# Reordered step schedule, earlier inverse-row loads, and separate staging for the last task's final row sets

A Trainium2 kernel in raw Bass, reviewed for correctness before it was run.

## The reference

~~~python
import numpy as np
import jax
import jax.numpy as jnp
def _softmax(x, axis=-1):
    return jax.nn.softmax(x, axis=axis)
def _gelu(x):
    return jax.nn.gelu(x, approximate=True)
def _silu(x):
    return jax.nn.silu(x)
def _sigmoid(x):
    return jax.nn.sigmoid(x)
def _layernorm(x, axis=-1, eps=1e-05):
    m = jnp.mean(x, axis=axis, keepdims=True)
    v = jnp.var(x, axis=axis, keepdims=True)
    return (x - m) / jnp.sqrt(v + eps)
def _scatter_add(tgt, idx, src, axis=0):
    return tgt.at[idx].add(src)
def _segment_sum(src, seg, n):
    return jax.ops.segment_sum(src, seg, n)
kernel_name = 'mk_conv_seq_d2_conv_nhwc768_r2_0c302d'
def setup_inputs(seed: int=0):
    np.random.seed(seed)
    _w = jnp.asarray
    def _rec_inputs():
        import jax
        import jax.numpy as jnp
        _gk = jax.random.key(seed)
        x = -2.692e-05 + 0.9999 * jax.random.normal(jax.random.fold_in(_gk, 1), (4, 45, 90, 384), jnp.float32)
        return x
    x = _rec_inputs()
    def _L0_conv_setup():
        import jax, jax.numpy as jnp
        import numpy as np
        NUM_BLOCKS = 8
        BLOCK = 48
        FACTOR = 1
        LAM = 0.01
        FRAC = 1.0
        SCALE = 0.02
        def _softshrink(v, lam):
            return jnp.where(v > lam, v - lam, jnp.where(v < -lam, v + lam, 0.0))
        key = jax.random.key(seed)
        k1, k2, k3, k4, k5 = jax.random.split(key, 5)
        B, H, W, C = (4, 45, 90, 384)
        x = jax.random.normal(k1, (B, H, W, C), jnp.float32)
        w1 = SCALE * jax.random.normal(k2, (2, NUM_BLOCKS, BLOCK, BLOCK * FACTOR), jnp.float32)
        b1 = SCALE * jax.random.normal(k3, (2, NUM_BLOCKS, BLOCK * FACTOR), jnp.float32)
        w2 = SCALE * jax.random.normal(k4, (2, NUM_BLOCKS, BLOCK * FACTOR, BLOCK), jnp.float32)
        b2 = SCALE * jax.random.normal(k5, (2, NUM_BLOCKS, BLOCK), jnp.float32)
        return {'x': x, 'w1': w1, 'b1': b1, 'w2': w2, 'b2': b2}
    _L0_conv_all = _L0_conv_setup()
    _L0_conv_in = {k: v for k, v in _L0_conv_all.items() if k in ('w1', 'b1', 'w2', 'b2')}
    del _L0_conv_all
    def _L1_conv_setup():
        import jax, jax.numpy as jnp
        import numpy as np
        NUM_BLOCKS = 8
        SPARSITY = 0.01
        HARD_FRAC = 1.0
        HSF = 1
        SCALE = 0.02
        def _softshrink(v, lam):
            return jnp.sign(v) * jnp.maximum(jnp.abs(v) - lam, 0.0)
        key = jax.random.key(seed)
        ks = jax.random.split(key, 5)
        B, H, W, C = (4, 45, 90, 384)
        nb, bs = (NUM_BLOCKS, C // NUM_BLOCKS)
        x = jax.random.normal(ks[0], (B, H, W, C), jnp.float32)
        w1 = SCALE * jax.random.normal(ks[1], (2, nb, bs, bs * HSF), jnp.float32)
        b1 = SCALE * jax.random.normal(ks[2], (2, nb, bs * HSF), jnp.float32)
        w2 = SCALE * jax.random.normal(ks[3], (2, nb, bs * HSF, bs), jnp.float32)
        b2 = SCALE * jax.random.normal(ks[4], (2, nb, bs), jnp.float32)
        return {'x': x, 'w1': w1, 'b1': b1, 'w2': w2, 'b2': b2}
    _L1_conv_all = _L1_conv_setup()
    _L1_conv_in = {k: v for k, v in _L1_conv_all.items() if k in ('w1', 'b1', 'w2', 'b2')}
    del _L1_conv_all
    return {'x': x, 'L0_conv_w1': _L0_conv_in['w1'], 'L0_conv_b1': _L0_conv_in['b1'], 'L0_conv_w2': _L0_conv_in['w2'], 'L0_conv_b2': _L0_conv_in['b2'], 'L1_conv_w1': _L1_conv_in['w1'], 'L1_conv_b1': _L1_conv_in['b1'], 'L1_conv_w2': _L1_conv_in['w2'], 'L1_conv_b2': _L1_conv_in['b2']}
def reference(x, L0_conv_w1, L0_conv_b1, L0_conv_w2, L0_conv_b2, L1_conv_w1, L1_conv_b1, L1_conv_w2, L1_conv_b2):
    import jax
    import jax.numpy as jnp
    def _L0_conv_ref(x, w1, b1, w2, b2):
        import jax, jax.numpy as jnp
        import numpy as np
        NUM_BLOCKS = 8
        BLOCK = 48
        FACTOR = 1
        LAM = 0.01
        FRAC = 1.0
        SCALE = 0.02
        def _softshrink(v, lam):
            return jnp.where(v > lam, v - lam, jnp.where(v < -lam, v + lam, 0.0))
        B, H, W, C = x.shape
        xf = x.astype(jnp.float32)
        f = jnp.fft.fft2(xf, axes=(1, 2), norm='ortho')
        Xh = f.real - f.imag
        Wf = W // 2 + 1
        Xh = Xh[:, :, :Wf, :].reshape(B, H, Wf, NUM_BLOCKS, BLOCK)
        total = H // 2 + 1
        kept = int(total * FRAC)
        lo, hi = (total - kept, min(total + kept, H))
        Xk = Xh[:, lo:hi, :kept]
        o1 = jax.nn.relu(jnp.einsum('bhwni,nio->bhwno', Xk, w1[0]) + b1[0])
        o2 = jnp.einsum('bhwni,nio->bhwno', o1, w2[0]) + b2[0]
        spec = jnp.zeros((B, H, Wf, NUM_BLOCKS, BLOCK), jnp.float32)
        spec = spec.at[:, lo:hi, :kept].set(_softshrink(o2, LAM))
        spec = spec.reshape(B, H, Wf, C).astype(jnp.complex64)
        y = jnp.fft.ifft2(spec, s=(H, W), axes=(1, 2), norm='ortho').real
        return y.astype(x.dtype) + x
    def _L1_conv_ref(x, w1, b1, w2, b2):
        import jax, jax.numpy as jnp
        import numpy as np
        NUM_BLOCKS = 8
        SPARSITY = 0.01
        HARD_FRAC = 1.0
        HSF = 1
        SCALE = 0.02
        def _softshrink(v, lam):
            return jnp.sign(v) * jnp.maximum(jnp.abs(v) - lam, 0.0)
        bias = x
        B, H, W, C = x.shape
        nb, bs = (NUM_BLOCKS, C // NUM_BLOCKS)
        Wh = W // 2 + 1
        xf = jnp.fft.rfft2(x.astype(jnp.float32), axes=(1, 2), norm='ortho')
        xf = xf.reshape(B, H, Wh, nb, bs)
        total_modes = H // 2 + 1
        kept_modes = int(total_modes * HARD_FRAC)
        r0 = total_modes - kept_modes
        r1 = min(total_modes + kept_modes, H)
        c1 = min(kept_modes, Wh)
        xs = xf[:, r0:r1, :c1]
        xr, xi = (jnp.real(xs), jnp.imag(xs))
        mm = lambda a, w: jnp.einsum('bhwni,nio->bhwno', a, w)
        o1r = jax.nn.relu(mm(xr, w1[0]) - mm(xi, w1[1]) + b1[0])
        o1i = jax.nn.relu(mm(xi, w1[0]) + mm(xr, w1[1]) + b1[1])
        o2r = _softshrink(mm(o1r, w2[0]) - mm(o1i, w2[1]) + b2[0], SPARSITY)
        o2i = _softshrink(mm(o1i, w2[0]) + mm(o1r, w2[1]) + b2[1], SPARSITY)
        z = jnp.zeros((B, H, Wh, nb, bs), jnp.complex64)
        z = z.at[:, r0:r1, :c1].set((o2r + 1j * o2i).astype(jnp.complex64))
        y = jnp.fft.irfft2(z.reshape(B, H, Wh, C), s=(H, W), axes=(1, 2), norm='ortho')
        return y.astype(x.dtype) + bias
    def _gn(v, G=32, eps=1e-05):
        B_, H_, W_, C_ = v.shape
        g = v.reshape(B_, H_, W_, G, C_ // G)
        m = jnp.mean(g, axis=(1, 2, 4), keepdims=True)
        s = jnp.var(g, axis=(1, 2, 4), keepdims=True)
        return ((g - m) / jnp.sqrt(s + eps)).reshape(v.shape)
    def _ln_c(v, eps=1e-06):
        m = jnp.mean(v, axis=-1, keepdims=True)
        s = jnp.var(v, axis=-1, keepdims=True)
        return (v - m) / jnp.sqrt(s + eps)
    def _ln_t(v, eps=1e-05):
        m = jnp.mean(v, axis=-1, keepdims=True)
        s = jnp.var(v, axis=-1, keepdims=True)
        return (v - m) / jnp.sqrt(s + eps)
    def _to_tokens(v):
        B_, H_, W_, C_ = v.shape
        return v.reshape(B_, H_ * W_, C_)
    def _from_tokens(t, like):
        return t.reshape(like.shape)
    x = _L0_conv_ref(x, L0_conv_w1, L0_conv_b1, L0_conv_w2, L0_conv_b2)
    x = _L1_conv_ref(x, L1_conv_w1, L1_conv_b1, L1_conv_w2, L1_conv_b2)
    return x
_drawn_inputs = setup_inputs
def setup_inputs(seed=0):
    import zlib
    import numpy as np
    out = dict(_drawn_inputs(seed))
    spreads = {}
    factors = {'L0_conv_w1': 8.0,
     'L0_conv_b1': 8.0,
     'L0_conv_w2': 8.0,
     'L0_conv_b2': 8.0,
     'L1_conv_w1': 4.64,
     'L1_conv_b1': 8.0,
     'L1_conv_w2': 3.845,
     'L1_conv_b2': 3.753}
    for name, (base, spread) in spreads.items():
        noise = np.random.default_rng([zlib.crc32(name.encode()), seed]).standard_normal(out[name].shape)
        drawn = base * np.exp(spread * noise) if base else spread * noise
        out[name] = jnp.asarray(drawn.astype(out[name].dtype))
    for name, factor in factors.items():
        out[name] = (out[name] * factor).astype(out[name].dtype)
    return out
~~~

## The kernel before

This version passed the check below.

~~~python
from contextlib import ExitStack
import numpy as np
import concourse.bass as bass
from concourse import mybir
F32 = mybir.dt.float32
ALU = mybir.AluOpType
ACT = mybir.ActivationFunctionType
B, H, W, C = 4, 45, 90, 384
KW, KWP = 23, 24
BS, NBLK = 48, 8
LAM = 0.01
HALVES = 2
HC = C // HALVES
TASKS = B * HALVES
STEP = 4
STEPS = -(-KW // STEP)
NSTEPS = TASKS * STEPS
GROUPS = -(-H // 4)
XCH = 8
NXC = -(-H // XCH)
IMGS, FS, BT, JR = 3, 4, 3, 3
LAST_POOL = (1, 4, 7, 10)
JSETS = [(0, 3), (3, 6), (6, 9), (9, 11), (11, 12)]
KH = [0] + [k for j in range(1, H // 2 + 1) for k in (j, H - j)]
def constants():
    norm = 1 / np.sqrt(H * W)
    w, kw, h, kh = np.arange(W), np.arange(KWP), np.arange(H), np.array(KH)
    parts = {}
    def put(name, rows, *at):
        full = np.zeros((128, rows.shape[1]))
        for a in at or (0,):
            full[a:a + rows.shape[0]] = rows
        parts[name] = full
    aw = 2 * np.pi * (np.outer(w, kw) % W) / W
    live = kw < KW
    put("w_fwd", np.concatenate([np.cos(aw) * live, -np.sin(aw) * live, np.zeros((W, 64 - 2 * KWP))], 1))
    ah = 2 * np.pi * (np.outer(h, kh) % H) / H
    co, si = np.cos(ah) * norm, np.sin(ah) * norm
    put("h_fwd", np.stack([np.concatenate([co, -si], 1), np.concatenate([si, co], 1)], 1).reshape(2 * H, 2 * H))
    put("h_inv_re", -np.concatenate([co.T, si.T], 1), 0, 64)
    put("h_inv_im", -np.concatenate([-si.T, co.T], 1), 0, 64)
    weight = np.where(kw == 0, 1.0, 2.0)[:KW, None]
    ai = aw.T[:KW]
    rows = np.stack([np.cos(ai) * weight, -np.sin(ai) * weight], 1).reshape(2 * KW, W)
    put("w_inv", np.concatenate([rows, np.zeros((2 * KW, 128 - W))], 1), 0, 64)
    put("ident", np.eye(128))
    sign = np.ones((128, 1))
    sign[BS:2 * BS] = -1
    put("sign", sign)
    lam = np.zeros((128, 1))
    lam[[BS, 64 + BS]] = LAM
    put("lam", lam)
    at, where = 0, {}
    for name, a in parts.items():
        where[name] = (at, a.shape[1])
        at += a.shape[1]
    return np.concatenate(list(parts.values()), 1).astype(np.float32), where
WCOLS = {"w10": HALVES * 2 * 64, "w20": HALVES * 2 * 64, "w1": 2 * HALVES * 2 * (2 * BS + 1), "w21": NBLK * 2 * BS,
         "bias0": HALVES * 2, "bias1": NBLK}
def weights(l0_w1, l0_b1, l0_w2, l0_b2, l1_w1, l1_b1, l1_w2, l1_b2):
    w = {n: np.zeros((128, m), np.float32) for n, m in WCOLS.items()}
    w10, w20 = w["w10"].reshape(128, HALVES, 2, 64), w["w20"].reshape(128, HALVES, 2, 64)
    w1, w21 = w["w1"].reshape(128, 2, HALVES * 2, 2 * BS + 1), w["w21"].reshape(128, NBLK, 2 * BS)
    bias0 = w["bias0"].reshape(128, HALVES, 2)
    bias0[:], w["bias1"][:] = 1.0, 1.0
    for n in range(NBLK):
        f, q, ab = n // 4, n // 2 % 2, n % 2
        w10[64 * ab:64 * ab + BS, f, q, 0:BS] = l0_w1[0, n]
        w20[64 * q:64 * q + BS, f, ab, 0:BS] = l0_w2[0, n]
        w20[64 * q + BS, f, ab, 0:BS] = l0_b2[0, n]
        bias0[64 * q:64 * q + BS, f, ab] = l0_b1[0, n]
        for i in range(2):
            w21[2 * BS, n, i * BS:(i + 1) * BS] = l1_b2[i, n]
            w["bias1"][i * BS:(i + 1) * BS, n] = l1_b1[i, n]
            for o in range(2):
                w1[64 * ab:64 * ab + BS, i, n // 2, o * BS:(o + 1) * BS] = l1_w1[i ^ o, n]
                w21[i * BS:(i + 1) * BS, n, o * BS:(o + 1) * BS] = l1_w2[i ^ o, n]
    return np.concatenate(list(w.values()), 1)
def kws(g):
    return min(STEP, KW - STEP * (g % STEPS))
def schedule():
    order = [("fwd", 0, g) for g in range(GROUPS)]
    order += [("load", 0), ("load", 1), ("a", 0), ("x", 0)]
    fwd, inv = [[] for _ in range(NSTEPS + 2)], [[] for _ in range(NSTEPS + 2)]
    for s in range(NSTEPS):
        t, i = divmod(s, STEPS)
        if 1 <= i < 4 and t + 1 < TASKS:
            fwd[s] = [("fwd", t + 1, 4 * (i - 1) + k) for k in range(4)]
        if i >= 3 and 0 < t < TASKS - 1:
            inv[s] = [("inv", t - 1, 3 * (i - 3) + k) for k in range(3)]
        if i == 0 and t > 1:
            inv[s] = [("inv", t - 2, 9 + k) for k in range(3)]
    held = [("inv", TASKS - 2, g) for g in range(GROUPS)]
    for s, n in ((NSTEPS - 2, 2), (NSTEPS - 1, 2), (NSTEPS, 3)):
        inv[s], held = held[:n], held[n:]
    for s in range(NSTEPS + 2):
        t, i = divmod(s, STEPS)
        if s + 2 < NSTEPS:
            order.append(("load", s + 2))
        if 0 < s <= NSTEPS:
            order.append(("c1", s - 1))
        order += inv[s][0:1]
        if s > 1:
            order.append(("e", s - 2))
        order += inv[s][1:2]
        if s < NSTEPS:
            order.append(("c0", s))
        if 0 < s <= NSTEPS:
            order.append(("d1", s - 1))
        if s < NSTEPS:
            order.append(("d0", s))
        if s < 3:
            order.append(("x", 2 * s + 1))
        order += fwd[s][0:2]
        if s + 1 < NSTEPS:
            order.append(("a", s + 1))
        if i == 2 and 0 < t < TASKS:
            order += [("rows", t - 1, j) for j in range(JR)]
        order += fwd[s][2:4]
        if s < 2:
            order.append(("x", 2 * s + 2))
        if 0 < s <= NSTEPS:
            order.append(("t", s - 1))
        order += inv[s][2:3]
    order += held
    order += [("rows", TASKS - 1, j) for j in range(JR)]
    order += [("inv", TASKS - 1, g) for g in range(GROUPS)]
    return order
def spectral_layers(nc, x, wts, const, out, where):
    ctx = ExitStack()
    with ctx:
        sb = lambda name, shape: ctx.enter_context(nc.sbuf_tensor(name, shape, F32))
        sem = lambda name: ctx.enter_context(nc.semaphore(name))
        scr_f = [nc.dram_tensor(f"scr_f{t}", (H, 2, KWP, HC), F32, kind="Internal").ap() for t in range(TASKS)]
        scr_i = [nc.dram_tensor(f"scr_i{t}", (KWP, 2, H, HC), F32, kind="Internal").ap() for t in range(TASKS)]
        img = [sb(f"img{k}", [128, H, HC]) for k in range(IMGS)]
        cst = sb("cst", [128, const.shape[1]])
        K = {n: cst[:, a:a + m] for n, (a, m) in where.items()}
        wt = sb("wt", [128, sum(WCOLS.values())])
        at, V = 0, {}
        for n, m in WCOLS.items():
            V[n] = wt[:, at:at + m]
            at += m
        w10 = [V["w10"].rearrange("p (f q o) -> p f q o", f=HALVES, q=2), sb("w10_neg", [128, HALVES, 2, 64])]
        w20 = V["w20"].rearrange("p (f q o) -> p f q o", f=HALVES, q=2)
        w1 = V["w1"].rearrange("p (r n o) -> p r n o", r=2, n=HALVES * 2)
        w21 = V["w21"].rearrange("p (n o) -> p n o", n=NBLK)
        bias0, bias1 = V["bias0"].rearrange("p (f q) -> p f q", f=HALVES), V["bias1"]
        fs = [sb(f"fs{k}", [128, 2 * HC]) for k in range(FS)]
        bt = [sb(f"bt{k}", [128, STEP * HC + 16]) for k in range(BT)]
        xs = [sb(f"xs{k}", [128, 2, STEP, 2 * H]) for k in range(2)]
        o10 = sb("o10", [128, 2, STEP * H])
        p0 = sb("p0", [128, 2, STEP * H])
        ev = sb("ev", [128, 2, H])
        nt = [sb(f"nt{k}", [128, 2, STEP, 64]) for k in range(2)]
        o11 = sb("o11", [128, 4, STEP, 64])
        p1 = sb("p1", [128, 2, 2 * HC])
        ns = sb("ns", [128, 2, 4, 2, BS])
        et = [sb(f"et{k}", [128, STEP, HC]) for k in range(2)]
        jr = [sb(f"jr{k}", [128, 3, 2 * HC]) for k in range(JR)]
        ps = ctx.enter_context(nc.psum_tensor("ps", [128, 8, 512], F32))
        P0, P1, P2, P3 = 0, 2, 4, 6
        c_ld = sem("const_loaded")
        w_ld = sem("weights_loaded")
        y_last = sem("y_of_last_task_stored")
        i_act, i_pool = sem("last_inv_copied_act"), sem("last_inv_added_pool")
        w_ok = sem("weights_ready")
        pads = sem("pads_cleared")
        x_clr = [sem(f"x{k}_spare_rows_cleared") for k in range(IMGS)]
        x_odd = sem("x0_odd_chunks_spare_rows_cleared")
        j_clr = sem("inverse_rows_spare_cleared")
        x_ld = [[sem(f"x{k}_{c}_loaded") for c in range(NXC)] for k in range(IMGS)]
        x_first = [[sem(f"x{k}_{c}_first_loaded") for c in range(NXC)] for k in range(2)]
        y_st = [[sem(f"y{k}_{c}_stored") for c in range(NXC)] for k in range(IMGS)]
        f_mm, f_cp = sem("fwd_product"), sem("fwd_copied")
        f_st = [sem(f"f{k}_stored") for k in range(FS)]
        b_ld = [sem(f"b{k}_loaded") for k in range(BT)]
        a_mm, a_act, a_dve = sem("a_product"), sem("a_copied_act"), sem("a_copied_dve")
        c0_mm, c0_act, c0_dve = sem("c0_product"), sem("c0_relu_act"), sem("c0_relu_dve")
        d0_mm, d0_p, d0_ss, d0_ev, d0_sym, re_ok = (sem("d0_product"), sem("d0_clipped"), sem("d0_shrunk"), sem("d0_kw0_shrunk"),
                                                  sem("d0_kw0_even"), sem("re_added"))
        c1_mm, c1_act, c1_dve = sem("c1_product"), sem("c1_relu_act"), sem("c1_relu_dve")
        d1_mm, d1_p, d1_ss = sem("d1_product"), sem("d1_clipped"), sem("d1_shrunk")
        t_mm, t_add = sem("t_product"), sem("t_added")
        e_mm, e_act, e_dve = sem("e_product"), sem("e_copied_act"), sem("e_copied_dve")
        e_st = [sem(f"e{k}_stored") for k in range(2)]
        j_ld = [sem(f"j{k}_loaded") for k in range(JR)]
        i_mm, i_add = sem("inv_product"), sem("inv_added")
        order = schedule()
        NT = NSTEPS
        jset = {g: j for j, (a, b) in enumerate(JSETS) for g in range(a, b)}
        def bank_of(t, j):
            n = t * len(JSETS) + j
            return n % JR, n // JR
        def set_dmas(j):
            return 1 if JSETS[j][0] == GROUPS - 1 else 2
        def rows_landed(t, j):
            k, _ = bank_of(t, j)
            n = t * len(JSETS) + j
            return sum(16 * set_dmas(m % len(JSETS)) for m in range(k, n + 1, JR))
        def f_dmas(g):
            return 1 if g == GROUPS - 1 else 2
        def f_stored(t, g):
            n = t * GROUPS + g
            return sum(16 * f_dmas(m % GROUPS) for m in range(n % FS, n + 1, FS))
        def hrows(g):
            return 4 * g, min(4 * g + 4, H)
        def x_loaded(t, c):
            k, used = t % IMGS, t // IMGS
            if k < 2:
                return (x_ld[k][c], 16 * used) if used else (x_first[k][c], 16)
            return x_ld[k][c], 16 * (used + 1)
        def last_added(g):
            if g in LAST_POOL:
                return i_pool, LAST_POOL.index(g) + 1
            return i_add, (TASKS - 1) * GROUPS + len([m for m in range(g + 1) if m not in LAST_POOL])
        def block_no(t, n):
            return 4 * (t % HALVES) + n
        block = ctx.enter_context(nc.Block())
        @block.sync
        def _(sp):
            sp.dma_start(cst[:, :], const).then_inc(c_ld, 16)
            for kind, *what in order:
                if kind == "fwd":
                    t, g = what
                    n, (h0, h1) = t * GROUPS + g, hrows(g)
                    k = n % FS
                    sp.wait_ge(f_cp, n + 1)
                    for r in range(f_dmas(g)):
                        a, b = h0 + 2 * r, min(h0 + 2 * r + 2, h1)
                        sp.dma_start(scr_f[t][a:b].rearrange("h e k c -> (e k) h c"),
                                     fs[k][64 * r:64 * r + 2 * KWP, 0:(b - a) * HC].rearrange("q (h c) -> q h c", c=HC)).then_inc(f_st[k], 16)
                if kind == "load":
                    s, = what
                    t, i = divmod(s, STEPS)
                    if i == 0:
                        for g in range(GROUPS - FS, GROUPS):
                            sp.wait_ge(f_st[(t * GROUPS + g) % FS], f_stored(t, g))
                    if s < BT:
                        sp.wait_ge(pads, 1 + s)
                    if s >= BT:
                        sp.wait_ge(a_mm, 2 * (s - BT + 1))
                    rows = scr_f[t].rearrange("h e k c -> (h e) k c")[:, STEP * i:STEP * i + kws(s), :]
                    sp.dma_start(bt[s % BT][0:2 * H, 0:kws(s) * HC].rearrange("p (k c) -> p k c", c=HC), rows).then_inc(b_ld[s % BT], 16)
                if kind == "e":
                    s, = what
                    t, i = divmod(s, STEPS)
                    sp.wait_ge(e_act, s + 1)
                    sp.wait_ge(e_dve, s + 1)
                    sp.dma_start(scr_i[t][STEP * i:STEP * i + STEP].rearrange("k e h c -> (e h) k c"),
                                 et[s % 2][0:2 * H, :, :]).then_inc(e_st[s % 2], 16)
                if kind == "rows" or (kind == "inv" and what[1] in (2, 5)):
                    t, j = what if kind == "rows" else (what[0], jset[what[1]] + JR)
                    k, used = bank_of(t, j)
                    if j == 0:
                        for e in range(2):
                            sp.wait_ge(e_st[(t * STEPS + STEPS - 1 - e) % 2], 16 * ((t * STEPS + STEPS - 1 - e) // 2 + 1))
                    if not used:
                        sp.wait_ge(j_clr, j + 1)
                    if used:
                        m = t * len(JSETS) + j - JR
                        sp.wait_ge(i_mm, m // len(JSETS) * GROUPS + JSETS[m % len(JSETS)][1])
                    g0, g1 = JSETS[j]
                    rows = scr_i[t].rearrange("k e h c -> (k e) h c")
                    if g0 == GROUPS - 1:
                        sp.dma_start(jr[k][0:2 * KWP, 0, 0:HC], rows[:, 4 * g0, :]).then_inc(j_ld[k], 16)
                    else:
                        four = rows[:, 4 * g0:4 * g1, :].rearrange("q (g r s) c -> q g r (s c)", r=2, s=2)
                        for r in range(2):
                            sp.dma_start(jr[k][64 * r:64 * r + 2 * KWP, 0:g1 - g0, :], four[:, :, r, :]).then_inc(j_ld[k], 16)
                if kind == "inv" and what[0] == TASKS - 1:
                    g, (h0, h1), (b, f) = what[1], hrows(what[1]), divmod(TASKS - 1, HALVES)
                    sp.wait_ge(*last_added(g))
                    sp.dma_start(out[b, h0:h1, :, f * HC:(f + 1) * HC].rearrange("h w c -> w h c"), img[(TASKS - 1) % IMGS][0:W, h0:h1, :]).then_inc(y_last, 16)
            sp.wait_ge(y_last, 16 * GROUPS)
        @block.gpsimd
        def _(pool):
            for c in range(1, NXC, 2):
                nc.gpsimd.memset(img[0][64:128, c * XCH:min(c * XCH + XCH, H), :], 0.0).then_inc(x_odd, 1)
            pool.wait_ge(x_odd, NXC // 2)
            for t in bt:
                nc.gpsimd.memset(t[:], 0.0).then_inc(pads, 1)
            for t in (o11, *nt, ns):
                nc.gpsimd.memset(t[:], 0.0).then_inc(pads, 1)
            pool.wait_ge(pads, 7)
            for k in (1, 2):
                nc.gpsimd.memset(img[k][64:128, :, :], 0.0).then_inc(x_clr[k], 1)
                pool.wait_ge(x_clr[k], 1)
            def refill(t, c):
                k, t1 = t % IMGS, t + IMGS
                if t1 < TASKS:
                    r0, r1 = c * XCH, min(c * XCH + XCH, H)
                    b, f = divmod(t1, HALVES)
                    pool.wait_ge(y_st[k][c], 16 * (t // IMGS + 1))
                    pool.dma_start(img[k][0:W, r0:r1, :], x[b, r0:r1, :, f * HC:(f + 1) * HC].rearrange("h w c -> w h c")).then_inc(x_ld[k][c], 16)
            for kind, *what in order:
                if kind == "d0":
                    s, = what
                    pool.wait_ge(a_act, s + 1)
                    pool.wait_ge(a_dve, s + 1)
                    pool.wait_ge(d0_ss, 2 * s + 2)
                    pool.wait_ge(d0_sym, 2 * (s // STEPS + 1))
                    re = xs[s % 2][:, :, 0:kws(s), 0:H]
                    nc.gpsimd.tensor_tensor(re, re, nt[s % 2][:, :, 0:kws(s), 0:H], ALU.subtract).then_inc(re_ok, 1)
                    if s < NXC:
                        r0, r1 = s * XCH, min(s * XCH + XCH, H)
                        pool.dma_start(img[2][0:W, r0:r1, :], x[1, r0:r1, :, 0:HC].rearrange("h w c -> w h c")).then_inc(x_ld[2][s], 16)
                if kind == "inv" and what[0] < TASKS - 1 and (what[1] % 2 == 1 or what[1] == GROUPS - 1):
                    t, g = what
                    c, k, (b, f) = g // 2, t % IMGS, divmod(t, HALVES)
                    r0, r1 = c * XCH, min(c * XCH + XCH, H)
                    pool.wait_ge(i_add, t * GROUPS + g + 1)
                    pool.dma_start(out[b, r0:r1, :, f * HC:(f + 1) * HC].rearrange("h w c -> w h c"), img[k][0:W, r0:r1, :]).then_inc(y_st[k][c], 16)
                    if c > 0:
                        refill(t, c - 1)
                if kind == "inv" and what[0] == TASKS - 1 and what[1] in LAST_POOL:
                    t, g = what
                    n, (h0, h1) = LAST_POOL.index(g), hrows(g)
                    pool.wait_ge(i_act, n + 1)
                    y = img[t % IMGS][0:W, h0:h1, :].rearrange("p (r s) c -> p r (s c)", r=2)
                    nc.gpsimd.tensor_tensor(y, p1[0:W], y, ALU.add).then_inc(i_pool, 1)
                if kind == "load" and what[0] % STEPS == 3 and what[0] // STEPS >= 2:
                    refill(what[0] // STEPS - 2, NXC - 1)
            for t in range(TASKS - IMGS, TASKS - 1):
                for c in range(NXC):
                    pool.wait_ge(y_st[t % IMGS][c], 16 * (t // IMGS + 1))
        @block.scalar
        def _(act):
            for c in range(NXC):
                r0, r1 = c * XCH, min(c * XCH + XCH, H)
                act.wait_ge(x_odd if c % 2 else x_clr[0], c // 2 + 1)
                act.dma_start(img[0][0:W, r0:r1, :], x[0, r0:r1, :, 0:HC].rearrange("h w c -> w h c")).then_inc(x_first[0][c], 16)
            act.dma_start(wt[:, :], wts).then_inc(w_ld, 16)
            for kind, *what in order:
                if kind == "fwd" and what[0] > 0:
                    t, g = what
                    n, (h0, h1) = t * GROUPS + g, hrows(g)
                    k, rows, cols = n % FS, (112, 2 * KWP)[g == GROUPS - 1], min(2, h1 - h0) * HC
                    if n >= FS:
                        act.wait_ge(f_st[k], f_stored((n - FS) // GROUPS, (n - FS) % GROUPS))
                    act.wait_ge(f_mm, n + 1)
                    nc.scalar.activation(fs[k][0:rows, 0:cols], ps[0:rows, P3 + g % 2, 0:cols], ACT.Copy).then_inc(f_cp, 1)
                if kind == "x":
                    c, = what
                    r0, r1 = c * XCH, min(c * XCH + XCH, H)
                    act.wait_ge(x_clr[1], 1)
                    act.dma_start(img[1][0:W, r0:r1, :], x[0, r0:r1, :, HC:2 * HC].rearrange("h w c -> w h c")).then_inc(x_first[1][c], 16)
                if kind == "a":
                    s, = what
                    act.wait_ge(a_mm, 2 * s + 1)
                    nc.scalar.activation(xs[s % 2][:, 0, 0:kws(s), :], ps[:, P0, 0:kws(s) * 2 * H].rearrange("p (k m) -> p k m", m=2 * H), ACT.Copy).then_inc(a_act, 1)
                if kind == "c0":
                    s, = what
                    if s == 0:
                        act.wait_ge(w_ld, 16)
                    act.wait_ge(c0_mm, s + 1)
                    nc.scalar.activation(o10[:, 0, 0:kws(s) * H], ps[:, P1, 0:kws(s) * H], ACT.Relu,
                                         bias=bias0[:, s // STEPS % HALVES, 0:1]).then_inc(c0_act, 1)
                if kind == "d0":
                    s, = what
                    act.wait_ge(d0_mm, s + 1)
                    nc.scalar.activation(p0[:, :, 0:kws(s) * H], ps[:, P1:P1 + 2, 0:kws(s) * H], ACT.Relu).then_inc(d0_p, 1)
                if kind == "c1":
                    s, = what
                    n = kws(s) * H
                    for q in range(2):
                        b = block_no(s // STEPS, 2 * q)
                        act.wait_ge(c1_mm, 2 * s + 2)
                        nc.scalar.activation(o11[0:2 * BS + 1, 2 * q, 0:kws(s), 0:H],
                                             ps[0:2 * BS + 1, P2, q * STEP * H:q * STEP * H + n].rearrange("p (k m) -> p k m", m=H), ACT.Relu, bias=bias1[0:2 * BS + 1, b:b + 1]).then_inc(c1_act, 1)
                if kind == "d1":
                    s, = what
                    for p in range(2):
                        rows = 64 + H if 2 * p + 2 <= kws(s) else H
                        act.wait_ge(d1_mm, 2 * s + p + 1)
                        nc.scalar.activation(p1[0:rows, p, :], ps[0:rows, P2 + p, 0:2 * HC], ACT.Relu).then_inc(d1_p, 1)
                if kind == "e":
                    s, = what
                    if s >= 2:
                        act.wait_ge(e_st[s % 2], 16 * (s // 2))
                    act.wait_ge(e_mm, s + 1)
                    nc.scalar.activation(et[s % 2][0:2 * H, 0::2, :], ps[0:2 * H, P0, 0:2 * HC].rearrange("p (k c) -> p k c", c=HC), ACT.Copy).then_inc(e_act, 1)
                if kind == "inv" and what[0] == TASKS - 1 and what[1] in LAST_POOL:
                    t, g = what
                    n, B0 = LAST_POOL.index(g), 2 * (g % 4)
                    act.wait_ge(i_mm, t * GROUPS + g + 1)
                    act.wait_ge(d1_ss, 2 * NT)
                    if n > 0:
                        act.wait_ge(i_pool, n)
                    nc.scalar.activation(p1[0:W], ps[0:W, B0:B0 + 2, 0:2 * HC], ACT.Copy).then_inc(i_act, 1)
        @block.vector
        def _(dve):
            for c in range(0, NXC, 2):
                nc.vector.memset(img[0][64:128, c * XCH:min(c * XCH + XCH, H), :], 0.0).then_inc(x_clr[0], 1)
            for t in jr:
                nc.vector.memset(t[:], 0.0).then_inc(j_clr, 1)
            for kind, *what in order:
                if kind == "fwd" and what[0] == 0:
                    t, g = what
                    h0, h1 = hrows(g)
                    k, rows, cols = g % FS, (112, 2 * KWP)[g == GROUPS - 1], min(2, h1 - h0) * HC
                    if g >= FS:
                        dve.wait_ge(f_st[k], f_stored(0, g - FS))
                    dve.wait_ge(f_mm, g + 1)
                    nc.vector.tensor_copy(fs[k][0:rows, 0:cols], ps[0:rows, P3 + g % 2, 0:cols]).then_inc(f_cp, 1)
                if kind == "load" and what[0] == 0:
                    dve.wait_ge(c_ld, 16)
                    dve.wait_ge(w_ld, 16)
                    nc.vector.tensor_scalar(w10[1][:], w10[0], -1.0, None, ALU.mult).then_inc(w_ok, 1)
                    v = w20[:, :, :, 0:BS].rearrange("p f n o -> p (f n) o")
                    nc.vector.tensor_scalar(v, v, K["lam"], 0.5, ALU.add, ALU.mult).then_inc(w_ok, 1)
                    v = w1[0:112, 1, :, 0:BS]
                    nc.vector.tensor_scalar(v, v, -1.0, None, ALU.mult).then_inc(w_ok, 1)
                    v = w21[0:2 * BS, :, 0:BS]
                    nc.vector.tensor_scalar(v, v, K["sign"][0:2 * BS, :], None, ALU.mult).then_inc(w_ok, 1)
                    v = w21[2 * BS:2 * BS + 1, :, :]
                    nc.vector.tensor_scalar(v, v, LAM, None, ALU.add).then_inc(w_ok, 1)
                    dve.wait_ge(w_ok, 5)
                if kind == "a":
                    s, = what
                    dve.wait_ge(a_mm, 2 * s + 2)
                    nc.vector.tensor_copy(xs[s % 2][:, 1, 0:kws(s), :], ps[:, P0 + 1, 0:kws(s) * 2 * H].rearrange("p (k m) -> p k m", m=2 * H)).then_inc(a_dve, 1)
                if kind == "c0":
                    s, = what
                    dve.wait_ge(c0_mm, s + 1)
                    nc.vector.tensor_scalar(o10[:, 1, 0:kws(s) * H], ps[:, P1 + 1, 0:kws(s) * H],
                                            bias0[:, s // STEPS % HALVES, 1:2], 0.0, ALU.add, ALU.max).then_inc(c0_dve, 1)
                if kind == "d0":
                    s, = what
                    n, t0, even = kws(s), nt[s % 2], s % STEPS == 0
                    dve.wait_ge(d0_p, s + 1)
                    for q in range(2):
                        if even:
                            nc.vector.scalar_tensor_tensor(out=ev[:, q, :], in0=p0[:, q, 0:H], scalar=LAM, in1=ps[:, P1 + q, 0:H],
                                                           op0=ALU.min, op1=ALU.subtract).then_inc(d0_ev, 1)
                        k0 = int(even)
                        nc.vector.scalar_tensor_tensor(out=t0[:, q, k0:n, 0:H], in0=p0[:, q, k0 * H:n * H].rearrange("p (k m) -> p k m", m=H), scalar=LAM,
                                                       in1=ps[:, P1 + q, k0 * H:n * H].rearrange("p (k m) -> p k m", m=H),
                                                       op0=ALU.min, op1=ALU.subtract).then_inc(d0_ss, 1)
                    if even:
                        dve.wait_ge(d0_ev, 2 * (s // STEPS + 1))
                        one, two = (ev[:, :, k:H:2].unsqueeze(3).to_broadcast([128, 2, H // 2, 2]) for k in (1, 2))
                        nc.vector.tensor_tensor(t0[:, :, 0, 1:H].rearrange("p q (j r) -> p q j r", r=2), one, two, ALU.add).then_inc(d0_sym, 1)
                        nc.vector.tensor_tensor(t0[:, :, 0, 0:1], ev[:, :, 0:1], ev[:, :, 0:1], ALU.add).then_inc(d0_sym, 1)
                if kind == "c1":
                    s, = what
                    n = kws(s) * H
                    for q in range(2):
                        b = block_no(s // STEPS, 2 * q + 1)
                        dve.wait_ge(c1_mm, 2 * s + 2)
                        nc.vector.tensor_scalar(o11[0:2 * BS + 1, 2 * q + 1, 0:kws(s), 0:H],
                                                ps[0:2 * BS + 1, P2 + 1, q * STEP * H:q * STEP * H + n].rearrange("p (k m) -> p k m", m=H),
                                                bias1[0:2 * BS + 1, b:b + 1], 0.0, ALU.add, ALU.max).then_inc(c1_dve, 1)
                if kind == "d1":
                    s, = what
                    for p in range(2):
                        rows = 64 + H if 2 * p + 2 <= kws(s) else H
                        dve.wait_ge(d1_p, 2 * s + p + 1)
                        nc.vector.scalar_tensor_tensor(out=ns[0:rows, p].rearrange("p n r c -> p (n r c)"), in0=p1[0:rows, p, :], scalar=2 * LAM,
                                                       in1=ps[0:rows, P2 + p, 0:2 * HC], op0=ALU.min, op1=ALU.subtract).then_inc(d1_ss, 1)
                if kind == "t":
                    s, = what
                    dve.wait_ge(t_mm, s + 1)
                    for p in range(2):
                        rows = 64 + H if 2 * p + 2 <= kws(s) else H
                        v = ns[0:rows, p, :, 0, :]
                        nc.vector.tensor_tensor(v, ps[0:rows, P1, 256 * p:256 * p + 256].rearrange("p (n c) -> p n c", c=64)[:, :, 0:BS], v, ALU.add).then_inc(t_add, 1)
                if kind == "e":
                    s, = what
                    n = kws(s) // 2
                    if s >= 2:
                        dve.wait_ge(e_st[s % 2], 16 * (s // 2))
                    dve.wait_ge(e_mm, s + 1)
                    nc.vector.tensor_copy(et[s % 2][0:2 * H, 1:2 * n:2, :], ps[0:2 * H, P0 + 1, 0:n * HC].rearrange("p (k c) -> p k c", c=HC)).then_inc(e_dve, 1)
                if kind == "inv" and (what[0] < TASKS - 1 or what[1] not in LAST_POOL):
                    t, g = what
                    h0, h1 = hrows(g)
                    B0 = P3 if t < TASKS - 1 else 2 * (g % 4)
                    dve.wait_ge(i_mm, t * GROUPS + g + 1)
                    y = img[t % IMGS][0:W, h0:h1, :]
                    if h1 - h0 == 4:
                        y, p = y.rearrange("p (r s) c -> p r (s c)", r=2), ps[0:W, B0:B0 + 2, 0:2 * HC]
                    else:
                        y, p = y.rearrange("p h c -> p (h c)"), ps[0:W, B0, 0:HC]
                    nc.vector.tensor_tensor(y, p, y, ALU.add).then_inc(i_add, 1)
        @block.tensor
        def _(pe):
            mm = nc.tensor.matmul
            pe.wait_ge(c_ld, 16)
            tenant = [[], []]
            def vacate(bank):
                for sem_, n in tenant[bank]:
                    pe.wait_ge(sem_, n)
            for kind, *what in order:
                if kind == "fwd":
                    t, g = what
                    h0, h1 = hrows(g)
                    if g % 2 == 0:
                        pe.wait_ge(*x_loaded(t, g // 2))
                    vacate(g % 2)
                    for r in range(f_dmas(g)):
                        a, b = h0 + 2 * r, min(h0 + 2 * r + 2, h1)
                        last = mm(ps[64 * r:64 * r + 64, P3 + g % 2, 0:(b - a) * HC], K["w_fwd"],
                                  img[t % IMGS][:, a:b, :].rearrange("p h c -> p (h c)"), start=True, stop=True)
                    last.then_inc(f_mm, 1)
                    tenant[g % 2] = [(f_cp, t * GROUPS + g + 1)]
                if kind == "inv":
                    t, g = what
                    j = jset[g]
                    k, _ = bank_of(t, j)
                    if g == JSETS[j][0]:
                        pe.wait_ge(j_ld[k], rows_landed(t, j))
                    at = g - JSETS[j][0]
                    if t < TASKS - 1:
                        B0 = P3
                        vacate(0)
                        vacate(1)
                    else:
                        B0 = 2 * (g % 4)
                        if g < 4:
                            pe.wait_ge(i_add, t * GROUPS)
                            pe.wait_ge(t_add, 2 * NT)
                            pe.wait_ge(d0_ss, 2 * NT)
                            pe.wait_ge(e_act, NT)
                            pe.wait_ge(e_dve, NT)
                        elif g - 4 in LAST_POOL:
                            pe.wait_ge(i_act, LAST_POOL.index(g - 4) + 1)
                        else:
                            pe.wait_ge(*last_added(g - 4))
                    h0, h1 = hrows(g)
                    for r in range((h1 - h0 + 1) // 2):
                        n = min(2, h1 - h0 - 2 * r) * HC
                        last = mm(ps[:, B0 + r, 0:n], K["w_inv"][64 * r:64 * r + 64, :], jr[k][64 * r:64 * r + 64, at, 0:n], start=True, stop=True)
                    last.then_inc(i_mm, 1)
                    tenant[0] = tenant[1] = [(i_add, t * GROUPS + g + 1)]
                if kind == "a":
                    s, = what
                    if s >= 3:
                        pe.wait_ge(e_act, s - 2)
                        pe.wait_ge(e_dve, s - 2)
                    pe.wait_ge(b_ld[s % BT], 16 * (s // BT + 1))
                    for q in range(2):
                        for k in range(kws(s)):
                            for ab in range(2):
                                at = k * HC + (2 * q + ab) * BS
                                last = mm(ps[64 * ab:64 * ab + 64, P0 + q, k * 2 * H:(k + 1) * 2 * H], bt[s % BT][:, at:at + 64],
                                          K["h_fwd"], start=True, stop=True)
                        last.then_inc(a_mm, 1)
                if kind == "c0":
                    s, = what
                    n, f, xt = kws(s) * H, s // STEPS % HALVES, xs[s % 2]
                    if s == 0:
                        pe.wait_ge(w_ok, 5)
                    pe.wait_ge(a_act, s + 1)
                    pe.wait_ge(a_dve, s + 1)
                    if s > 0:
                        pe.wait_ge(d0_ss, 2 * s)
                    if s > 1:
                        pe.wait_ge(t_add, 2 * s - 2)
                    for im in range(2):
                        for ab in range(2):
                            for q in range(2):
                                k = slice(64 * ab, 64 * ab + 64)
                                last = mm(ps[64 * q:64 * q + 64, P1 + ab, 0:n], w10[im][k, f, q, :], xt[k, q, 0:kws(s), im * H:(im + 1) * H],
                                          start=im == 0, stop=im == 1)
                    last.then_inc(c0_mm, 1)
                if kind == "d0":
                    s, = what
                    n, f = kws(s) * H, s // STEPS % HALVES
                    pe.wait_ge(c0_act, s + 1)
                    pe.wait_ge(c0_dve, s + 1)
                    for q in range(2):
                        for ab in range(2):
                            k = slice(64 * q, 64 * q + 64)
                            last = mm(ps[64 * ab:64 * ab + 64, P1 + q, 0:n], w20[k, f, ab, :], o10[k, ab, 0:n], start=True, stop=True)
                    last.then_inc(d0_mm, 1)
                if kind == "c1":
                    s, = what
                    n, f, xt = kws(s) * H, s // STEPS % HALVES, xs[s % 2]
                    pe.wait_ge(re_ok, s + 1)
                    if s > 0:
                        pe.wait_ge(d1_ss, 2 * s)
                    for q in range(2):
                        for im in range(2):
                            for ab in range(2):
                                k = slice(64 * ab, 64 * ab + 64)
                                last = mm(ps[0:2 * BS + 1, P2 + ab, q * STEP * H:q * STEP * H + n], w1[k, im, 2 * f + q, :],
                                          xt[k, q, 0:kws(s), im * H:(im + 1) * H], start=im == 0, stop=im == 1)
                        last.then_inc(c1_mm, 1)
                if kind == "d1":
                    s, = what
                    if s == 0:
                        pe.wait_ge(pads, 7)
                    pe.wait_ge(c1_act, 2 * s + 2)
                    pe.wait_ge(c1_dve, 2 * s + 2)
                    for p in range(2):
                        kw = min(2, kws(s) - 2 * p)
                        rows = 64 + H if kw == 2 else H
                        for b in range(4):
                            last = mm(ps[0:rows, P2 + p, b * 2 * BS:(b + 1) * 2 * BS],
                                      o11[:, b, 2 * p:2 * p + kw, :].rearrange("p k m -> p (k m)")[:, 0:rows],
                                      w21[:, block_no(s // STEPS, b), :], start=True, stop=True)
                        last.then_inc(d1_mm, 1)
                if kind == "t":
                    s, = what
                    pe.wait_ge(d1_ss, 2 * s + 2)
                    if s + 1 < NT:
                        pe.wait_ge(d0_ss, 2 * s + 4)
                    for p in range(2):
                        kw = min(2, kws(s) - 2 * p)
                        rows = 64 + H if kw == 2 else H
                        for q in range(2):
                            last = nc.tensor.transpose(ps[0:rows, P1, 256 * p + 128 * q:256 * p + 128 * q + 128],
                                                       nt[s % 2][:, q, 2 * p:2 * p + kw, :].rearrange("p k m -> p (k m)")[:, 0:rows], K["ident"])
                    last.then_inc(t_mm, 1)
                if kind == "e":
                    s, = what
                    if s + 2 < NT:
                        pe.wait_ge(a_act, s + 3)
                        pe.wait_ge(a_dve, s + 3)
                    pe.wait_ge(t_add, 2 * s + 2)
                    for p in range(2):
                        for im in range(2):
                            for r in range(min(2, kws(s) - 2 * p)):
                                k = slice(64 * r, 64 * r + 64)
                                last = mm(ps[0:2 * H, P0 + r, p * HC:(p + 1) * HC], K[("h_inv_re", "h_inv_im")[im]][k, :],
                                          ns[k, p, :, im, :], start=im == 0, stop=im == 1)
                    last.then_inc(e_mm, 1)
            pe.wait_ge(*last_added(GROUPS - 1))
            pe.wait_ge(i_pool, len(LAST_POOL))
    return nc
def kernel(**inputs):
    import concourse.bacc as bacc
    from concourse.bass_utils import run_bass_kernel_spmd
    nc = bacc.Bacc("TRN2", target_bir_lowering=False, num_devices=1)
    const, where = constants()
    arrays, args = {}, []
    arrays["x"] = np.ascontiguousarray(inputs["x"])
    arrays["weights"] = weights(*(np.asarray(inputs[f"L{l}_conv_{n}"]) for l in range(2) for n in ("w1", "b1", "w2", "b2")))
    arrays["const"] = const
    for name, a in arrays.items():
        args.append(nc.dram_tensor(name, a.shape, mybir.dt.from_np(a.dtype), kind="ExternalInput").ap())
    out = nc.dram_tensor("y", (B, H, W, C), F32, kind="ExternalOutput").ap()
    spectral_layers(nc, *args, out, where)
    r = run_bass_kernel_spmd(nc, [arrays], core_ids=[0])
    return r.results[0]["y"]
~~~

## The change

The change shortens stalls around the inverse transform. In steps that follow a full batch of three inverse groups, the `e` stage is issued ahead of `c1`, so its products and copies fill the time the previous inverse addition needs. The inverse rows of a finished task are fetched one step earlier. For the last task all five row sets are fetched up front, with sets 3 and 4 placed in the idle `bt` buffers and signalled by their own semaphores `j_tail`.

~~~diff
--- before.py
+++ after.py
@@ -96,14 +96,12 @@
     for s in range(NSTEPS + 2):
         t, i = divmod(s, STEPS)
         if s + 2 < NSTEPS:
             order.append(("load", s + 2))
-        if 0 < s <= NSTEPS:
-            order.append(("c1", s - 1))
-        order += inv[s][0:1]
-        if s > 1:
-            order.append(("e", s - 2))
-        order += inv[s][1:2]
+        c1 = [("c1", s - 1)] if 0 < s <= NSTEPS else []
+        e = [("e", s - 2)] if s > 1 else []
+        first, second = (e, c1) if s > 0 and len(inv[s - 1]) == 3 else (c1, e)
+        order += first + inv[s][0:1] + second + inv[s][1:2]
         if s < NSTEPS:
             order.append(("c0", s))
         if 0 < s <= NSTEPS:
             order.append(("d1", s - 1))
@@ -113,18 +111,18 @@
             order.append(("x", 2 * s + 1))
         order += fwd[s][0:2]
         if s + 1 < NSTEPS:
             order.append(("a", s + 1))
-        if i == 2 and 0 < t < TASKS:
+        if i == 1 and 0 < t < TASKS:
             order += [("rows", t - 1, j) for j in range(JR)]
         order += fwd[s][2:4]
         if s < 2:
             order.append(("x", 2 * s + 2))
         if 0 < s <= NSTEPS:
             order.append(("t", s - 1))
         order += inv[s][2:3]
     order += held
-    order += [("rows", TASKS - 1, j) for j in range(JR)]
+    order += [("rows", TASKS - 1, j) for j in range(len(JSETS))]
     order += [("inv", TASKS - 1, g) for g in range(GROUPS)]
     return order
 def spectral_layers(nc, x, wts, const, out, where):
     ctx = ExitStack()
@@ -184,8 +182,9 @@
         t_mm, t_add = sem("t_product"), sem("t_added")
         e_mm, e_act, e_dve = sem("e_product"), sem("e_copied_act"), sem("e_copied_dve")
         e_st = [sem(f"e{k}_stored") for k in range(2)]
         j_ld = [sem(f"j{k}_loaded") for k in range(JR)]
+        j_tail = [sem(f"last_set{j}_loaded") for j in range(JR, len(JSETS))]
         i_mm, i_add = sem("inv_product"), sem("inv_added")
         order = schedule()
         NT = NSTEPS
         jset = {g: j for j, (a, b) in enumerate(JSETS) for g in range(a, b)}
@@ -197,8 +196,12 @@
         def rows_landed(t, j):
             k, _ = bank_of(t, j)
             n = t * len(JSETS) + j
             return sum(16 * set_dmas(m % len(JSETS)) for m in range(k, n + 1, JR))
+        def set_rows(t, j):
+            if t == TASKS - 1 and j >= JR:
+                return bt[j - JR][:, 0:(JSETS[j][1] - JSETS[j][0]) * 2 * HC].rearrange("p (g c) -> p g c", c=2 * HC)
+            return jr[bank_of(t, j)[0]]
         def f_dmas(g):
             return 1 if g == GROUPS - 1 else 2
         def f_stored(t, g):
             n = t * GROUPS + g
@@ -248,27 +251,30 @@
                     sp.wait_ge(e_act, s + 1)
                     sp.wait_ge(e_dve, s + 1)
                     sp.dma_start(scr_i[t][STEP * i:STEP * i + STEP].rearrange("k e h c -> (e h) k c"),
                                  et[s % 2][0:2 * H, :, :]).then_inc(e_st[s % 2], 16)
-                if kind == "rows" or (kind == "inv" and what[1] in (2, 5)):
+                if kind == "rows" or (kind == "inv" and what[0] < TASKS - 1 and what[1] in (2, 5)):
                     t, j = what if kind == "rows" else (what[0], jset[what[1]] + JR)
                     k, used = bank_of(t, j)
+                    landed = j_tail[j - JR] if t == TASKS - 1 and j >= JR else j_ld[k]
                     if j == 0:
                         for e in range(2):
                             sp.wait_ge(e_st[(t * STEPS + STEPS - 1 - e) % 2], 16 * ((t * STEPS + STEPS - 1 - e) // 2 + 1))
                     if not used:
                         sp.wait_ge(j_clr, j + 1)
-                    if used:
+                    if t == TASKS - 1 and j >= JR:
+                        sp.wait_ge(a_mm, 2 * NT)
+                    elif used:
                         m = t * len(JSETS) + j - JR
                         sp.wait_ge(i_mm, m // len(JSETS) * GROUPS + JSETS[m % len(JSETS)][1])
                     g0, g1 = JSETS[j]
                     rows = scr_i[t].rearrange("k e h c -> (k e) h c")
                     if g0 == GROUPS - 1:
-                        sp.dma_start(jr[k][0:2 * KWP, 0, 0:HC], rows[:, 4 * g0, :]).then_inc(j_ld[k], 16)
+                        sp.dma_start(set_rows(t, j)[0:2 * KWP, 0, 0:HC], rows[:, 4 * g0, :]).then_inc(landed, 16)
                     else:
                         four = rows[:, 4 * g0:4 * g1, :].rearrange("q (g r s) c -> q g r (s c)", r=2, s=2)
                         for r in range(2):
-                            sp.dma_start(jr[k][64 * r:64 * r + 2 * KWP, 0:g1 - g0, :], four[:, :, r, :]).then_inc(j_ld[k], 16)
+                            sp.dma_start(set_rows(t, j)[64 * r:64 * r + 2 * KWP, 0:g1 - g0, :], four[:, :, r, :]).then_inc(landed, 16)
                 if kind == "inv" and what[0] == TASKS - 1:
                     g, (h0, h1), (b, f) = what[1], hrows(what[1]), divmod(TASKS - 1, HALVES)
                     sp.wait_ge(*last_added(g))
                     sp.dma_start(out[b, h0:h1, :, f * HC:(f + 1) * HC].rearrange("h w c -> w h c"), img[(TASKS - 1) % IMGS][0:W, h0:h1, :]).then_inc(y_last, 16)
@@ -508,9 +514,12 @@
                     t, g = what
                     j = jset[g]
                     k, _ = bank_of(t, j)
                     if g == JSETS[j][0]:
-                        pe.wait_ge(j_ld[k], rows_landed(t, j))
+                        if t == TASKS - 1 and j >= JR:
+                            pe.wait_ge(j_tail[j - JR], 16 * set_dmas(j))
+                        else:
+                            pe.wait_ge(j_ld[k], rows_landed(t, j))
                     at = g - JSETS[j][0]
                     if t < TASKS - 1:
                         B0 = P3
                         vacate(0)
@@ -529,9 +538,9 @@
                             pe.wait_ge(*last_added(g - 4))
                     h0, h1 = hrows(g)
                     for r in range((h1 - h0 + 1) // 2):
                         n = min(2, h1 - h0 - 2 * r) * HC
-                        last = mm(ps[:, B0 + r, 0:n], K["w_inv"][64 * r:64 * r + 64, :], jr[k][64 * r:64 * r + 64, at, 0:n], start=True, stop=True)
+                        last = mm(ps[:, B0 + r, 0:n], K["w_inv"][64 * r:64 * r + 64, :], set_rows(t, j)[64 * r:64 * r + 64, at, 0:n], start=True, stop=True)
                     last.then_inc(i_mm, 1)
                     tenant[0] = tenant[1] = [(i_add, t * GROUPS + g + 1)]
                 if kind == "a":
                     s, = what
~~~

## The check

The check is the build for the chip, then a run in the instruction-level simulator with its race detector on. The run must end, and the outputs must be finite and agree with the reference within bounds. The ways it can end:

A. it passes
B. a data race: two accesses to the same memory (SBUF, PSUM or DRAM) that nothing orders, a PSUM bank conflict among them
C. a semaphore race: a wait that different increments can meet, or an increment or clear that is not ordered with a wait and can change what the wait sees
D. deadlock or hang: instructions wait on each other for ever, whether the build finds the cycle, the simulator stops, or the run times out
E. NaN or inf turns up in an output or on the way
F. wrong values: finite, but they differ from the reference by more than the check allows
G. a read of memory that was never written or still holds another tile's data, or an access out of bounds
H. the build refuses the kernel: no space, an operand or instruction that the hardware rules do not allow, or a check of the builder such as low-precision accumulation
I. the chip stops the program with an error

## The review, before the run

Sizes: 8 tasks, 6 steps each, NSTEPS = 48, 12 groups, 5 row sets, JR = 3.

**`bt` reused as staging (least trusted place).** Sets 3 and 4 of task 7 go to `bt[0]` and `bt[1]`.
- Earlier readers are the `a` matmuls. SP waits `a_mm >= 2 * NT` = 96, and `a` increments twice per step for 48 steps, so 96 means the last one is done.
- Each `a` first waits its `b_ld`, so no load into `bt` is still in flight. `load` stops at step 47, so nothing writes `bt` afterwards.
- Size: set 3 needs 2 × 384 = 768 columns of 784, and set 4 needs 384.
- The DMA fills partitions 0–47, and for set 3 also 64–111, while the matmul reads 64 per half. `jr` had zeros in the spare rows; `bt` has old spectral data in 48–63 and the pad memset's zeros in 112–127. All of it is finite, because the whole of `bt` was cleared before the first load. `w_inv` holds 46 rows at offsets 0 and 64 and zeros elsewhere, so the stale rows add 0, not NaN.
- Group 11 has one image row, so only `r = 0` is multiplied and only partitions 0–63 of `bt[1]` are read.

**Row semaphores.**
- `j_tail[0]` gets two DMAs and PE waits 16·2 = 32. `j_tail[1]` gets one and PE waits 16.
- Sets 38 and 39 no longer increment `j_ld`. PE calls `rows_landed` for task 7 only with n = 35, 36, 37, whose sums never include 38 or 39.
- The SP branch for groups 2 and 5 now requires `what[0] < TASKS - 1`, so these sets are not loaded twice.
- There are about 101 semaphores, of the 256 on the core, of which some are reserved.

**Rows moved to `i == 1`.** For task T this is step 6T+7.
- That step emits `e(6T+5)`, the task's last, before `rows`. The two `e_st` waits therefore name stores already issued, and their totals cover all earlier stores of each parity.
- Bank reuse waits `i_mm` up to 12(T−1)+12. `inv(T-1, 9..11)` sits in step 6T+6, its last group at that step's end, so it comes earlier.
- For T = 6 (step 43), `inv(5, 9..11)` is in step 42.
- For T = 0 the banks are unused and `j_clr` is waited.
- For task 7, sets 0–2 wait `i_mm` 81, 83 and 84. The held groups of task 6 precede them.
- The later `fwd` stores on SP are delayed, but nothing ahead of them depends on them.

**`e` before `c1`.** In step s:
- `e(s-2)` needs `a_act`/`a_dve` s+1 from `a(s)` and `t_add` 2s−2 from `t(s-2)`. Both are in step s−1.
- `c1(s-1)` needs `re_ok` s from `d0(s-1)` and `d1_ss` 2s−2 from `d1(s-2)`. Both are in step s−1.
- Neither needs the other. All engines walk the same `order` and every wait names earlier work, so no cycle forms.
- The banks are disjoint: `e` uses 0–1, `c1` 4–5, `inv` 6–7. `tenant` is rebuilt from the new order.
- `ns`: `d1(s-1)` overwrites what `e(s-2)` reads. Its DVE write follows `d1_p`, which follows `d1_mm`, and PE still issues `e` before `d1`.
- `xs`: PE reads it in `c1(s-1)`, still before `a(s+1)`, whose copies wait `a_mm`.
- `o11`: its writers wait `c1_mm`, behind `d1(s-2)` on PE.
- Final steps: `e(46)` and `e(47)` skip the `a_act` wait. They rely on `t_add`, behind `d1` and the previous `e` copies on ACT and DVE. `e` still precedes `d1` and `t`, so that chain holds.
- `s > 0` stops `inv[-1]` from being read. Step 49 has no `c1` and an empty `inv`.

**Shapes and numerics.** `four[:, :, r, :]` is [48, 2, 384] for set 3, matching its destination. The moving operand is [64, 384] or [64, 192], within one bank. No arithmetic changed.

Chances: A 92, B 3, C 1, D 1.5, E 0.5, F 1, G 0.5, H 0.5, I 0.
Forecast: A

## The result

The version passed the check. It also gave the right result on a Trainium2 chip.

## An earlier try

An earlier version of this change failed with a semaphore race:

~~~text
SemaphoreRace: SP (I-729) increments semaphore 196:j2_loaded from 352 to 368 and is not ordered after PE (I-7760)'s wait for it >= 352, which can be met by SP (I-720) (incremented it to 336), SP (I-721) (incremented it to 352) and also by SP (I-721) (incremented it to 352) and this update: on hardware the wait may pass after either.
~~~

From that version to this one:

~~~diff
--- before.py
+++ after.py
@@ -183,6 +183,7 @@
         e_mm, e_act, e_dve = sem("e_product"), sem("e_copied_act"), sem("e_copied_dve")
         e_st = [sem(f"e{k}_stored") for k in range(2)]
         j_ld = [sem(f"j{k}_loaded") for k in range(JR)]
+        j_tail = [sem(f"last_set{j}_loaded") for j in range(JR, len(JSETS))]
         i_mm, i_add = sem("inv_product"), sem("inv_added")
         order = schedule()
         NT = NSTEPS
@@ -254,6 +255,7 @@
                 if kind == "rows" or (kind == "inv" and what[0] < TASKS - 1 and what[1] in (2, 5)):
                     t, j = what if kind == "rows" else (what[0], jset[what[1]] + JR)
                     k, used = bank_of(t, j)
+                    landed = j_tail[j - JR] if t == TASKS - 1 and j >= JR else j_ld[k]
                     if j == 0:
                         for e in range(2):
                             sp.wait_ge(e_st[(t * STEPS + STEPS - 1 - e) % 2], 16 * ((t * STEPS + STEPS - 1 - e) // 2 + 1))
@@ -267,11 +269,11 @@
                     g0, g1 = JSETS[j]
                     rows = scr_i[t].rearrange("k e h c -> (k e) h c")
                     if g0 == GROUPS - 1:
-                        sp.dma_start(set_rows(t, j)[0:2 * KWP, 0, 0:HC], rows[:, 4 * g0, :]).then_inc(j_ld[k], 16)
+                        sp.dma_start(set_rows(t, j)[0:2 * KWP, 0, 0:HC], rows[:, 4 * g0, :]).then_inc(landed, 16)
                     else:
                         four = rows[:, 4 * g0:4 * g1, :].rearrange("q (g r s) c -> q g r (s c)", r=2, s=2)
                         for r in range(2):
-                            sp.dma_start(set_rows(t, j)[64 * r:64 * r + 2 * KWP, 0:g1 - g0, :], four[:, :, r, :]).then_inc(j_ld[k], 16)
+                            sp.dma_start(set_rows(t, j)[64 * r:64 * r + 2 * KWP, 0:g1 - g0, :], four[:, :, r, :]).then_inc(landed, 16)
                 if kind == "inv" and what[0] == TASKS - 1:
                     g, (h0, h1), (b, f) = what[1], hrows(what[1]), divmod(TASKS - 1, HALVES)
                     sp.wait_ge(*last_added(g))
@@ -513,7 +515,10 @@
                     j = jset[g]
                     k, _ = bank_of(t, j)
                     if g == JSETS[j][0]:
-                        pe.wait_ge(j_ld[k], rows_landed(t, j))
+                        if t == TASKS - 1 and j >= JR:
+                            pe.wait_ge(j_tail[j - JR], 16 * set_dmas(j))
+                        else:
+                            pe.wait_ge(j_ld[k], rows_landed(t, j))
                     at = g - JSETS[j][0]
                     if t < TASKS - 1:
                         B0 = P3
~~~

## Which parts matter

Each of these was run through the same check:

- the change without its part at lines 266 to 270 (from `sp.dma_start(jr[k][0:2 * KWP, 0, 0:HC], rows[:, 4 * g0, :]).then_inc(j`) of the kernel before: failed with a data race ("RaceCondition: Single-core race (core 0) / WRITE(jr2) without proper synchronization with prior op READ(jr2) which is PE instruction #2986, but this WRITE is only synchronized with PE instructions through #2985. The current op is SDMA packets on HWDGE queue of SP (qSPDynamicHW) engines 0,1,2,3,4,5,6,7,8,9,10,11,12,13,14,15 (#350 on engine 0). / Prior Instruction I-7763 :  PE Matmult wait:S[e_copied_dve]>=48 out=[dt.float32@ps_set:[[4096, 128], [1, 384]]] in=[dt.float32@jr2_set:[[1152, 64], [1, 384]], dt.float32@cst_set+334:[[592, 64], [1, 128]]] start_te")
- the change without its part at lines 512 to 533 (from `pe.wait_ge(j_ld[k], rows_landed(t, j))`) of the kernel before: deadlocked ("DeadlockException: Deadlock detected! / simulate(): machine quiescent with 8 timeline(s) still parked — deadlock: /   core 0 I-1173: parked on SemWait { wait: SyncWait { sync_type: semaphore, id: 103, ant_name: Some("last_inv_copied_act"), wait_mode: sem_ge_imm, wait_value: Some(4), wait_reg: None }, receive_overhead_ns: 35 }")

## Why

**Sets 3 and 4 of task 7: the row semaphores.** Row set n uses bank n % 3, and task 7 owns n = 35 to 39. PE's wait for set 35 is on `j_ld[2]`. Bank 2 has had sets 2, 5, …, 35 by then. That is 12 sets, of which 14 and 29 are single-DMA sets, so the value is 16·(24 − 2) = 352.

Before the change, set 38 used the same semaphore but was issued only after `sp.wait_ge(i_mm, ...)` for 84 + 3 = 87. PE had already passed its wait for 352 by then. That one wait both protected `jr[2]` and separated the counts. The new code replaces it with `sp.wait_ge(a_mm, 2 * NT)`, which says nothing about PE's row waits.

The earlier try kept set 38 on `j_ld[2]`. The tool then named the wait `>= 352` on `j2_loaded` and the increment from 352 to 368. By the count above, 368 is the first DMA of set 38. The page DMA: Bandwidth & Descriptors of the Trainium skill gives the hazard: with two DMAs in flight on one semaphore, early engine completions of the later one can fill the earlier one's count.

The cure is `landed = j_tail[j - JR] if t == TASKS - 1 and j >= JR else j_ld[k]`, with PE waiting `16 * set_dmas(j)`. That is 32 for set 3 and 16 for set 4, and each is the full total of its semaphore.

**Where the rows land.** `set_rows` sends these sets to `bt[0]` and `bt[1]`. SP first waits for all 96 increments of `a_mm`, so the last `a` matmul has read `bt`. No later `load` writes it. With the destination and increment reverted, set 38 went back into `jr[2]` with the `a_mm` wait in place of the `i_mm` wait for 87. The tool reported WRITE(jr2) against a PE read of jr2. By the bank count, that bank holds set 35, which groups 0 to 2 read.

Set 3 needs 768 of 784 columns. Rows of `bt` that the DMA does not fill hold finite older data or zeros, and `w_inv` is zero from row 46 of each half.

**The PE side must match.** In code order, SP's five `rows` for task 7 stand before every `inv` of task 7. Within the latter, PE's group 9 stands before ACT's copy of group 10, which stands before Pool's `pool.wait_ge(i_act, n + 1)` for group 10.

With the PE part reverted, group 9 asks `j_ld[2]` for 352 + 32 = 384. SP has posted set 38 on `j_tail[0]`, so the count stays at 352. By the code, PE stops there, ACT lacks `i_mm` for group 10, and Pool never sees `i_act` 4. The printed park on `last_inv_copied_act` with value 4 fits, since only Pool's group 10 asks for 4. The other seven timelines are not shown.

**Rows at `i == 1`.** Step 6T+7 emits `e(6T+5)` before `rows`, so the `e_st` waits name stores already issued. `inv(T-1, 9..11)` is in step 6T+6, so the bank waits name earlier work. Moving the fetch a further step earlier, to `i == 0`, would place it before that `e` and stop SP on a store it had not issued (not run).

**`e` before `c1`.** Both depend on work of the step before, and their PSUM banks are disjoint (0–1 and 4–5). `e` still precedes `d1`, which overwrites `ns`. Had `e` moved past `d1`, nothing would keep `ns` from being overwritten before it was read (not run).

**Not settled.** The reordering and the earlier fetch were not tested apart. Removing only the `a_mm` wait was not run. Nothing shown says whether the change saves time.

## On a chip

The result states that this version also gave the right result on a Trainium2 chip, so correctness there was observed. A simulator pass alone leaves open how the 16 DMA engines, which by the skill's DMA page finish independently, interleave in other runs; whether the new order is faster is shown by nothing here.

## The review in hindsight

The forecast was right. The deciding step was "Sets 38 and 39 no longer increment `j_ld`", together with the check that PE calls `rows_landed` for task 7 only with n = 35, 36 and 37. The earlier try failed at exactly that place, and the version under review differs from it by that separation.

The match of totals, 32 and 16 against two DMAs and one, closed the deadlock that appears when the PE side is left on `j_ld`. The `a_mm >= 96` argument closed the reuse of `bt`.

One step was thin. The review showed that the counts of `j_ld` were correct but did not say why two new semaphores were needed. The dropped wait on `i_mm` had also kept set 38's increments behind PE's wait for 352. Stating that would have turned a count check into an ordering check, which is the one the race detector makes.

## What to carry to other kernels

When a DMA moves to a new buffer and its old reuse wait is replaced, ask what else that wait ordered. It may also have kept the increments of a shared semaphore apart from an earlier wait. Give transfers that can now be in flight together and are waited for separately their own semaphores, and change destination, increment, wait and operand together: leaving the sender's half behind gave a data race here, and leaving the receiver's half behind gave a deadlock.
